# MoE tail rewritten: every expert tile accumulates straight into the output tensor in token-row order, the host does the final reordering, and the on-chip tail with its buffers and semaphores is removed

A Trainium2 kernel in raw Bass, reviewed for correctness before it was run.

## The reference

~~~python
import numpy as np
import jax
import jax.numpy as jnp
def _softmax(x, axis=-1):
    return jax.nn.softmax(x, axis=axis)
def _gelu(x):
    return jax.nn.gelu(x, approximate=True)
def _silu(x):
    return jax.nn.silu(x)
def _sigmoid(x):
    return jax.nn.sigmoid(x)
def _layernorm(x, axis=-1, eps=1e-05):
    m = jnp.mean(x, axis=axis, keepdims=True)
    v = jnp.var(x, axis=axis, keepdims=True)
    return (x - m) / jnp.sqrt(v + eps)
def _scatter_add(tgt, idx, src, axis=0):
    return tgt.at[idx].add(src)
def _segment_sum(src, seg, n):
    return jax.ops.segment_sum(src, seg, n)
kernel_name = 'mk_metaformer_d1_conv_nchw2048_r4_f9501d'
def setup_inputs(seed: int=0):
    np.random.seed(seed)
    _w = jnp.asarray
    def _rec_inputs():
        import jax
        import jax.numpy as jnp
        _gk = jax.random.key(seed)
        x = -0.0003929 + 0.9999 * jax.random.normal(jax.random.fold_in(_gk, 1), (4, 512, 16, 32), jnp.float32)
        return x
    x = _rec_inputs()
    def _L0_conv_setup():
        import jax, jax.numpy as jnp
        import numpy as np
        B, L, H, D = (4, 512, 16, 32)
        KERNEL_SIZES = (3, 7, 15)
        C = H * D
        def _causal_dwconv(x_flat, w):
            k = w.shape[-1]
            return jax.lax.conv_general_dilated(x_flat, w, window_strides=(1,), padding=[(k - 1, 0)], dimension_numbers=('NCH', 'OIH', 'NCH'), feature_group_count=x_flat.shape[1])
        key = jax.random.key(seed)
        k0, k1, k2, k3, k4 = jax.random.split(key, 5)
        x = jax.random.normal(k0, (B, L, H, D), dtype=jnp.float32)
        w3 = jax.random.normal(k1, (C, 1, 3), dtype=jnp.float32) * 0.02
        w7 = jax.random.normal(k2, (C, 1, 7), dtype=jnp.float32) * 0.02
        w15 = jax.random.normal(k3, (C, 1, 15), dtype=jnp.float32) * 0.02
        bound = 1.0 / np.sqrt(3 * D)
        w_mix = jax.random.uniform(k4, (D, 3 * D), dtype=jnp.float32, minval=-bound, maxval=bound)
        return {'x': x, 'w3': w3, 'w7': w7, 'w15': w15, 'w_mix': w_mix}
    _L0_conv_all = _L0_conv_setup()
    _L0_conv_in = {k: v for k, v in _L0_conv_all.items() if k in ('w3', 'w7', 'w15', 'w_mix')}
    del _L0_conv_all
    def _L0_ffn_setup():
        import jax, jax.numpy as jnp
        import numpy as np
        NUM_EXPERTS = 8
        TOP_K = 2
        FFN_DIM = 512
        HIDDEN_DIM = 1024
        key = jax.random.key(seed)
        k0, k1, k2, k3, k4 = jax.random.split(key, 5)
        scale = 0.02
        return {'hidden_states': jax.random.normal(k0, (2, 256, FFN_DIM), dtype=jnp.float32), 'gate_w': jax.random.normal(k1, (NUM_EXPERTS, FFN_DIM), dtype=jnp.float32) * scale, 'w1': jax.random.normal(k2, (NUM_EXPERTS, FFN_DIM, HIDDEN_DIM), dtype=jnp.float32) * scale, 'w2': jax.random.normal(k3, (NUM_EXPERTS, HIDDEN_DIM, FFN_DIM), dtype=jnp.float32) * scale, 'w3': jax.random.normal(k4, (NUM_EXPERTS, FFN_DIM, HIDDEN_DIM), dtype=jnp.float32) * scale}
    _L0_ffn_all = _L0_ffn_setup()
    _L0_ffn_in = {k: v for k, v in _L0_ffn_all.items() if k in ('gate_w', 'w1', 'w2', 'w3')}
    del _L0_ffn_all
    return {'x': x, 'L0_conv_w3': _L0_conv_in['w3'], 'L0_conv_w7': _L0_conv_in['w7'], 'L0_conv_w15': _L0_conv_in['w15'], 'L0_conv_w_mix': _L0_conv_in['w_mix'], 'L0_ffn_gate_w': _L0_ffn_in['gate_w'], 'L0_ffn_w1': _L0_ffn_in['w1'], 'L0_ffn_w2': _L0_ffn_in['w2'], 'L0_ffn_w3': _L0_ffn_in['w3']}
def reference(x, L0_conv_w3, L0_conv_w7, L0_conv_w15, L0_conv_w_mix, L0_ffn_gate_w, L0_ffn_w1, L0_ffn_w2, L0_ffn_w3):
    import jax
    import jax.numpy as jnp
    def _L0_conv_ref(x, w3, w7, w15, w_mix):
        import jax, jax.numpy as jnp
        import numpy as np
        B, L, H, D = (4, 512, 16, 32)
        KERNEL_SIZES = (3, 7, 15)
        C = H * D
        def _causal_dwconv(x_flat, w):
            k = w.shape[-1]
            return jax.lax.conv_general_dilated(x_flat, w, window_strides=(1,), padding=[(k - 1, 0)], dimension_numbers=('NCH', 'OIH', 'NCH'), feature_group_count=x_flat.shape[1])
        b, l, h, d = x.shape
        n_scales = 3
        x_flat = x.reshape(b, l, h * d).transpose(0, 2, 1)
        outs = [_causal_dwconv(x_flat, w) for w in (w3, w7, w15)]
        y = jnp.concatenate(outs, axis=1)
        y = y.reshape(b, h, n_scales * d, l).transpose(0, 3, 1, 2)
        return jnp.einsum('blhm,dm->blhd', y, w_mix)
    def _L0_ffn_ref(hidden_states, gate_w, w1, w2, w3):
        import jax, jax.numpy as jnp
        import numpy as np
        NUM_EXPERTS = 8
        TOP_K = 2
        FFN_DIM = 512
        HIDDEN_DIM = 1024
        origin_shape = hidden_states.shape
        x = hidden_states.reshape(-1, FFN_DIM)
        n_tokens = x.shape[0]
        router_logits = x @ gate_w.T
        routing_probs = jax.nn.softmax(router_logits.astype(jnp.float32), axis=-1)
        topk_w, topk_idx = jax.lax.top_k(routing_probs, TOP_K)
        topk_w = topk_w / jnp.sum(topk_w, axis=-1, keepdims=True)
        topk_w = topk_w.astype(x.dtype)
        token_ids = jnp.arange(n_tokens)[:, None]
        full_w = jnp.zeros((n_tokens, NUM_EXPERTS), dtype=x.dtype)
        full_w = full_w.at[token_ids, topk_idx].add(topk_w)
        h = jax.nn.silu(jnp.einsum('nf,efh->enh', x, w1)) * jnp.einsum('nf,efh->enh', x, w3)
        y = jnp.einsum('enh,ehf->enf', h, w2)
        out = jnp.einsum('enf,ne->nf', y, full_w)
        return out.reshape(origin_shape)
    def _gn(v, G=32, eps=1e-05):
        B_, C_, H_, W_ = v.shape
        g = v.reshape(B_, G, C_ // G, H_, W_)
        m = jnp.mean(g, axis=(2, 3, 4), keepdims=True)
        s = jnp.var(g, axis=(2, 3, 4), keepdims=True)
        return ((g - m) / jnp.sqrt(s + eps)).reshape(v.shape)
    def _ln_c(v, eps=1e-06):
        m = jnp.mean(v, axis=1, keepdims=True)
        s = jnp.var(v, axis=1, keepdims=True)
        return (v - m) / jnp.sqrt(s + eps)
    def _ln_t(v, eps=1e-05):
        m = jnp.mean(v, axis=-1, keepdims=True)
        s = jnp.var(v, axis=-1, keepdims=True)
        return (v - m) / jnp.sqrt(s + eps)
    def _to_tokens(v):
        B_, C_, H_, W_ = v.shape
        return v.reshape(B_, C_, H_ * W_).transpose(0, 2, 1)
    def _from_tokens(t, like):
        B_, C_, H_, W_ = like.shape
        return t.transpose(0, 2, 1).reshape(B_, C_, H_, W_)
    x = x + _L0_conv_ref(_ln_c(x), L0_conv_w3, L0_conv_w7, L0_conv_w15, L0_conv_w_mix)
    t = _to_tokens(x)
    t = t + _L0_ffn_ref(_ln_t(t), L0_ffn_gate_w, L0_ffn_w1, L0_ffn_w2, L0_ffn_w3)
    x = _from_tokens(t, x)
    return x
_drawn_inputs = setup_inputs
def setup_inputs(seed=0):
    import zlib
    import numpy as np
    out = dict(_drawn_inputs(seed))
    spreads = {}
    factors = {'L0_conv_w3': 4.47, 'L0_conv_w7': 3.127}
    for name, (base, spread) in spreads.items():
        noise = np.random.default_rng([zlib.crc32(name.encode()), seed]).standard_normal(out[name].shape)
        drawn = base * np.exp(spread * noise) if base else spread * noise
        out[name] = jnp.asarray(drawn.astype(out[name].dtype))
    for name, factor in factors.items():
        out[name] = (out[name] * factor).astype(out[name].dtype)
    return out
~~~

## The kernel before

This version passed the check below.

Parts that the change does not touch are left out, as marked.

~~~python
from contextlib import ExitStack
import concourse.bass as bass
from concourse import mybir
F32 = mybir.dt.float32
F32R = mybir.dt.float32r
I32 = mybir.dt.int32
ALU = mybir.AluOpType
ACT = mybir.ActivationFunctionType
AX_X = mybir.AxisListType.X
P = 128
NB = 4
L = 512
C = 512
NQ = L // P
D = 32
NBLK = C // D
TAPS = (3, 7, 15)
NS = len(TAPS)
LAGS = tuple(NQ * -(-(k + NQ - 1) // NQ) for k in TAPS)
PAD = max(LAGS) // NQ - 1
CHUNKS = NS * max(LAGS) // NQ
WB = 3
XB = 4
NG = C // P
NT = NB * NG
E = 8
TILES = NT * 2 + E - 1
SLOT_TILES = 2 * -(-(TILES + 2) // 2)
POOL_UNITS = 4
UNITS = 6
TOKENS = NT * P
EPS_C = 1e-6
EPS_T = 1e-5
def metaformer(nc, x, w3c, w7c, w15c, w_mix, gate_w, w1, w2, w3, out):
    taps_dram = (w3c, w7c, w15c)
    x_nat = x.rearrange("b (i q) h w -> b i q (h w)", q=NQ)
    out_nat = out.rearrange("b (i q) h w -> b i q (h w)", q=NQ)
    def raw_src(e, k):
        if k < 4:
            w = (w1, w3)[k % 2]
            cols = slice(512 * (k // 2), 512 * (k // 2) + 512)
            return w[bass.ds(e, 1), :, cols].rearrange("e (i q) n -> i (e q) n", q=NQ)
        rows = slice(512 * (k - 4), 512 * (k - 4) + 512)
        return w2[bass.ds(e, 1), rows, :].rearrange("e (c p) n -> p (e c) n", p=P)
    with ExitStack() as ctx:
        def sb(name, shape, dt=F32, c=ctx):
            return c.enter_context(nc.sbuf_tensor(name, shape, dt))
        def sem(name):
            return ctx.enter_context(nc.semaphore(name))
        xn_dram = nc.dram_tensor("xn_rows", [TOKENS, L], F32, kind="Internal").ap()
        acc_dram = nc.dram_tensor("acc_rows", [TOKENS + P, L], F32, kind="Internal").ap()
        ident = sb("ident", [P, P])
        below = sb("below", [P, P])
        ones = sb("ones", [P, P])
        iota = sb("iota", [P, P])
        thresholds = sb("thresholds", [P, 16])
        rank8 = sb("rank8", [P, E])
        earlier = sb("earlier", [P, E, E])
        tokid = sb("tokid", [P, NT])
        spare = sb("spare", [P, SLOT_TILES])
        src_i = sb("src_i", [P, SLOT_TILES], I32)
        dst_i = sb("dst_i", [P, SLOT_TILES], I32)
        slot_gate = sb("slot_gate", [P, SLOT_TILES])
        gather_at = sb("gather_at", [P, 1], I32)
        add_at = sb("add_at", [P, 1], I32)
        tile_expert = sb("tile_expert", [1, TILES], I32)
        tiles_before = sb("tiles_before", [1, 1], I32)
        last_at = sb("last_at", [P, NT])
        tile_last = sb("tile_last", [1, TILES], I32)
        with ExitStack() as s:
            X = sb("X", [P, NB, NBLK, NQ, D], c=s)
        with ExitStack() as s:
            ex = sb("ex", [P, NT, E], c=s)
            base = sb("base", [P, NT, E], c=s)
            picked = sb("picked", [P, 2, NT, E], c=s)
            small = sb("small", [P, 6, 2 * NT], c=s)
            over = sb("over", [P, E, 16], c=s)
            ntile, end, start_t = (sb(n, [P, E], c=s) for n in ("ntile", "end", "start_t"))
            upto = sb("upto", [P, E, E], c=s)
            passed = sb("passed", [1, SLOT_TILES, E], c=s)
            te = sb("te", [1, 3, SLOT_TILES], c=s)
            number, empty, final, last_number = (sb(n, [P, SLOT_TILES], c=s)
                                                 for n in ("number", "empty", "final", "last_number"))
            last_token = sb("last_token", [P, 2], c=s)
            sl_i = sb("sl_i", [P, 3, 2 * NT], I32, c=s)
            sl_f = sb("sl_f", [P, 2, 2 * NT], c=s)
            gate_hi = sb("gate_hi", [P, 2 * NT], F32R, c=s)
            gate_lo = sb("gate_lo", [P, 2 * NT], c=s)
            hot = sb("hot", [P, 2 * NT, SLOT_TILES], c=s)
            hot_token = sb("hot_token", [P, 2 * NT, SLOT_TILES], F32R, c=s)
            hot_gate = sb("hot_gate", [P, 2 * NT, 2, SLOT_TILES], F32R, c=s)
        with ExitStack() as s:
            ot = sb("ot", [P, NB, NQ, C], c=s)
        sb("held1", [P, NB * NBLK * P])
        with ExitStack() as s:
            xc = sb("xc", [P, 2, NQ, P], c=s)
            xnT = sb("xnT", [P, 2, NQ, P], c=s)
            xs = sb("xs", [P, NBLK, NB, PAD + P], c=s)
            xs_hi = sb("xs_hi", [P, NBLK, NB, PAD + P], F32R, c=s)
            wc = sb("wc", [P, WB, CHUNKS * P], c=s)
            wc_hi = sb("wc_hi", [P, WB, CHUNKS * P], F32R, c=s)
            taps = [sb(f"taps{n}", [P, NBLK, v], c=s) for n, v in enumerate(LAGS)]
# ... lines 103 to 105 left out
        with ExitStack() as s:
# ... lines 107 to 110 left out
            mix4 = sb("mix4", [D, NS, NQ, D], c=s)
        with ExitStack() as s:
            sb("held_xc", [P, 4 * NQ * P], c=s)
            xs_lo = sb("xs_lo", [P, NBLK, NB, PAD + P], F32R, c=s)
            sb("held_xs_hi", [P, NBLK, NB, PAD + P], c=s)
            wc_lo = sb("wc_lo", [P, WB, CHUNKS * P], F32R, c=s)
        with ExitStack() as s:
            w_lo = sb("w_lo", [P, UNITS, 4, 512], F32R, c=s)
            w_hi = sb("w_hi", [P, UNITS, 4, 512], F32R, c=s)
            w_raw = sb("w_raw", [P, UNITS, 4, 512], c=s)
        with ExitStack() as s:
            sb("held_halves", [P, 2 * UNITS * 4 * 512], c=s)
            rows = sb("rows", [P, NB, NG, L], c=s)
            last_hot = sb("last_hot", [P, NT * P], F32R, c=s)
        sb("held2", [P, 3 * UNITS * 4 * 512])
        with ExitStack() as s:
            cs = sb("cs", [P, 8, NB, P], c=s)
            xnb = sb("xnb", [P, XB, NQ, P], c=s)
            masks = sb("masks", [P, 2, NT, E], c=s)
            running = sb("running", [P, NT + 1, E], c=s)
            logits = sb("logits", [P, NT, E], c=s)
            counts = sb("counts", [P, 2, NT, E], c=s)
            top1 = sb("top1", [P, NT], c=s)
            rest, sel = (sb(n, [P, NT // 2, E], c=s) for n in ("rest", "sel"))
            top2, pick = (sb(n, [P, NT // 2], c=s) for n in ("top2", "pick"))
        with ExitStack() as s:
            sb("held_cs", [P, (NB * 8 + XB * NQ) * P], c=s)
            bn6 = sb("bn6", [P, NBLK, 6], c=s)
            mom = sb("mom", [P, 2, 6, NBLK], c=s)
        with ExitStack() as s:
            row_hot = sb("row_hot", [P, 2 * NT, P], F32R, c=s)
        with ExitStack() as s:
            hT_hi = sb("hT_hi", [P, 2, 4, P], F32R, c=s)
            hT_lo = sb("hT_lo", [P, 2, 4, P], F32R, c=s)
            y = sb("y", [P, L], c=s)
            y_hi = sb("y_hi", [P, NQ, P], F32R, c=s)
            y_lo = sb("y_lo", [P, NQ, P], F32R, c=s)
            sb("held_row_hot", [P, 512], c=s)
            xg = sb("xg", [P, NQ, P], c=s)
            xT_hi = sb("xT_hi", [P, NQ, P], F32R, c=s)
            xT_lo = sb("xT_lo", [P, NQ, P], F32R, c=s)
            h = sb("h", [P, 2, 512], c=s)
        sb("held3", [P, 7104])
        gateT = sb("gateT", [P, NQ, E])
        st6 = sb("st6", [P, 6])
        mv = sb("mv", [P, 2])
        rstd_t = sb("rstd_t", [P, 1])
        B = [ctx.enter_context(nc.psum_tensor(f"bank{n}", [P, 512], F32)) for n in range(8)]
# ... lines 159 to 183 left out
        src_ready, tables_ready, gate_ready = sem("src_ready"), sem("tables_ready"), sem("gate_ready")
        raw_in = [sem(f"raw_in{k}") for k in range(UNITS)]
        hi_ready = [sem(f"hi_ready{k}") for k in range(UNITS)]
        lo_ready = [sem(f"lo_ready{k}") for k in range(UNITS)]
        xg_in, xg_ps, xT_hi_out, xT_lo_out = sem("xg_in"), sem("xg_ps"), sem("xT_hi_out"), sem("xT_lo_out")
        unit_done = sem("unit_done")
        silu_out, h_out, hT_ps, hT_hi_out, hT_lo_out = (sem("silu_out"), sem("h_out"), sem("hT_ps"),
                                                        sem("hT_hi_out"), sem("hT_lo_out"))
        y_out, y_st = sem("y_out"), sem("y_st")
        all_added = sem("all_added")
        rows_in = [sem(f"rows_in{b}") for b in range(NB)]
        y_hi_out, y_lo_out, last_hot_ready = sem("y_hi_out"), sem("y_lo_out"), sem("last_hot_ready")
        rows_ps, out_st = sem("rows_ps"), sem("out_st")
        ot_out = [sem("ot_out_act"), sem("ot_out_dve")]
        CONSTS = 8
        STEPS = NBLK + 7
        BATCHES = ((0, 4), (4, 8), (8, NT))
        def counted_at(i):
            return {BATCHES[g][1] + 7: g for g in range(len(BATCHES) - 1)}.get(i)
        def gb(n):
            return n // NB, n % NB
        def tokens(n):
            g, b = gb(n)
# ... lines 207 to 210 left out
        def high_half(eng, e, k):
            eng.wait_ge(raw_in[k], (e + 1) * 16)
            eng.activation(w_hi[:, k, :, :], w_raw[:, UNITS - 1 - k, :, :], ACT.Copy).then_inc(hi_ready[k], 1)
        def low_half(eng, e, k):
            eng.wait_ge(hi_ready[k], e + 1)
            eng.tensor_tensor(w_lo[:, k, :, :], w_raw[:, UNITS - 1 - k, :, :], w_hi[:, k, :, :],
                              ALU.subtract).then_inc(lo_ready[k], 1)
        def taps_view(n):
            at = NBLK * sum(TAPS[:n])
# ... lines 220 to 224 left out
        def wc_low(eng, i):
            cols = slice(0, head_columns(i))
            eng.wait_ge(wc_hi_out, i + 1)
            eng.tensor_tensor(wc_lo[:, i % WB, cols], wc[:, i % WB, cols], wc_hi[:, i % WB, cols],
                              ALU.subtract).then_inc(wc_lo_out, 1)
        def to_blocks(eng, copy, c):
            eng.wait_ge(x_in[c], 16 * NB)
            for b in range(NB):
                copy(X[:, b, 4 * c:4 * c + 4, :, :],
                     xin[:, c % 2, b, :, :].rearrange("p q (k d) -> p k q d", d=D)).then_inc(x_blocks[c], 1)
        def x_low(eng, c):
            eng.wait_ge(xs_hi_out, c + 1)
            blocks = slice(4 * c, 4 * c + 4)
            eng.tensor_tensor(xs_lo[:, blocks, :, :], xs[:, blocks, :, :], xs_hi[:, blocks, :, :],
                              ALU.subtract).then_inc(xs_lo_out if c < NG - 1 else last_lo_out, 1)
        OB = 6
        EARLY = 5
        block = ctx.enter_context(nc.Block())
        @block.sync
        def _(sp):
            for c in range(NG):
                if c >= 2:
                    sp.wait_ge(x_blocks[c - 2], NB)
                for b in range(NB):
                    sp.dma_start(xin[:, c % 2, b, :, :], x_nat[b][:, :, P * c:P * c + P]).then_inc(x_in[c], 16)
            def load_unit(e, k):
                sp.dma_start(w_raw[:, UNITS - 1 - k, :, :], raw_src(e, k)).then_inc(raw_in[k], 16)
            for c in range(2, NG):
                sp.wait_ge(x_blocks[c], NB)
            sp.wait_ge(mom_ps, 2 * NG)
            for k in range(UNITS):
                if k == 2:
                    sp.wait_ge(xnT_ps, NT)
                load_unit(0, k)
            with sp.Fori(1, E) as e:
                for k in range(UNITS):
                    sp.wait_ge(lo_ready[k], e)
                    load_unit(e, k)
            sp.wait_ge(tables_ready, 1)
            before = sp.value_load(tiles_before[0:1, 0:1], min_val=E - 1, max_val=TILES - 1)
            for k in range(UNITS):
                sp.wait_ge(lo_ready[k], E)
            sp.wait_ge(y_st, before * 16)
            for b in range(NB):
                sp.dma_start(rows[:, b, :, :], acc_dram[C * b:C * b + C, :].rearrange("(g p) l -> p g l", p=P)
                             ).then_inc(rows_in[b], 16)
            for m in range(NB * 2):
                for part in ot_out:
                    sp.wait_ge(part, m + 1)
                b, q = m // 2, 2 * (m % 2)
                sp.dma_start(out_nat[b][:, q:q + 2, :], ot[:, b, q:q + 2, :]).then_inc(out_st, 16)
            sp.wait_ge(out_st, 16 * NB * 2)
            sp.wait_ge(all_added, 1)
        @block.gpsimd
        def _(pool):
            steps = [0]
            def then_next(ins):
                steps[0] += 1
                ins.then_inc(pool_step, 1)
                pool.wait_ge(pool_step, steps[0])
            for n in range(NS):
# ... lines 286 to 299 left out
            flat = dict(allow_small_or_imprecise_dtypes=True)
            pool.iota(iota[:], pattern=[[1, P]], base=0, channel_multiplier=0, **flat).then_inc(consts, 1)
            pool.iota(thresholds[:], pattern=[[P, 16]], base=0, channel_multiplier=0, **flat).then_inc(consts, 1)
            pool.iota(rank8[:], pattern=[[-1, E]], base=E, channel_multiplier=0, **flat).then_inc(consts, 1)
            pool.iota(spare[:], pattern=[[0, SLOT_TILES]], base=TOKENS + 1, channel_multiplier=1,
                      **flat).then_inc(consts, 1)
            pool.iota(tokid[:], pattern=[[P, NG], [C, NB]], base=1, channel_multiplier=1, **flat).then_inc(consts, 1)
            def multiply_taps(i):
                if i >= WB:
# ... lines 309 to 337 left out
            def gather(index):
                pool.indirect_dma_start(
                    out=xg[:].rearrange("p q i -> p (q i)"), out_offset=None, in_=xn_dram,
                    in_offset=bass.IndirectOffsetOnAxis(ap=index, axis=0)).then_inc(xg_in, 16)
            def pool_tile(t, t1, t2, added, following):
                last = pool.value_load(tile_last[0:1, bass.ds(t, 1)], min_val=0, max_val=1)
# ... lines 344 to 352 left out
                gather(gather_at[:, 0:1])
                pool.wait_ge(y_out, t1)
                pool.wait_ge(tables_ready, 1)
                pool.tensor_copy(add_at[:], dst_i[:, bass.ds(t, 1)]).then_inc(add_index, 1)
                pool.wait_ge(spare_st, 16)
                pool.wait_ge(add_index, t1)
                pool.indirect_dma_start(
                    out=acc_dram, out_offset=bass.IndirectOffsetOnAxis(ap=add_at[:, 0:1], axis=0),
                    in_=y[:], in_offset=None, compute_op=ALU.add).then_inc(y_st, 16)
                pool.wait_ge(y_st, added)
            for n in range(XB):
                pool.wait_ge(xn_st[n], 16 * NT // XB)
            for b in range(NB):
                pool.wait_ge(acc_st[b], 16 * NG)
            pool.wait_ge(src_ready, 1)
            gather(src_i[:, 0:1])
# ... lines 369 to 371 left out
            gather(gather_at[:, 0:1])
            pool.wait_ge(tables_ready, 1)
            pool_tile(0, 1, 2, 16, 1)
            with pool.Fori(1, TILES) as t:
# ... lines 376 to 381 left out
        def _(act):
# ... lines 383 to 396 left out
            def x_turned(c):
                for b in range(NB):
                    act.wait_ge(xt_ps0, NB * c + b + 1)
                    act.activation(xs[:, 4 * c:4 * c + 4, b, PAD:], B[2 + b][:].rearrange("p (k i) -> p k i", i=P),
                                   ACT.Copy).then_inc(xs_out, 1)
            def deviation(c):
                act.wait_ge(var_in, c + 1)
                act.activation(mom[:, c % 2, 3, :], mom[:, c % 2, 3, :], ACT.Sqrt).then_inc(sd_out, 1)
            def x_high(c):
                act.wait_ge(xs_norm, c + 1)
                blocks = slice(4 * c, 4 * c + 4)
                act.activation(xs_hi[:, blocks, :, :], xs[:, blocks, :, :], ACT.Copy).then_inc(xs_hi_out, 1)
            def wc_high(i):
                cols = slice(0, head_columns(i))
                act.wait_ge(wc_ready, i + 1)
                act.activation(wc_hi[:, i % WB, cols], wc[:, i % WB, cols], ACT.Copy).then_inc(wc_hi_out, 1)
            def convolved(i):
                act.wait_ge(conv_ps, i + 1)
                if i >= 8:
                    act.wait_ge(ct_ps, 4 * (i // 4 - 1))
                act.activation(cs[:, i % 8, :, :], B[i % 2][:].rearrange("p (b i) -> p b i", i=P),
                               ACT.Copy).then_inc(conv_out, 1)
            x_turned(0)
            wc_high(0)
# ... lines 421 to 440 left out
            for i in range(2, STEPS):
# ... lines 442 to 444 left out
                if 0 <= n < NT:
                    act.wait_ge(tok_ps, n + 1)
                    act.activation(tokens(n), B[4 + n % 2][:], ACT.Copy).then_inc(tok_out, 1)
                    act.wait_ge(tok_out, n + 1)
                    act.dma_start(acc_dram[P * col(n):P * col(n) + P, :], tokens(n)).then_inc(acc_st[n % NB], 16)
                    if n == 0:
                        act.dma_start(acc_dram[TOKENS:, :], tokens(0)).then_inc(spare_st, 16)
                    act.wait_ge(var_in, NG + n + 1)
                    act.activation(rstd_t[:], rstd_t[:], ACT.Sqrt).then_inc(sd_out, 1)
                n = i - 6
                if 0 <= n < NT:
# ... lines 456 to 459 left out
                    if n >= 2:
                        act.wait_ge(logit_ps, n - 1)
                    act.activation(xnT[:, n % 2, :, :].rearrange("p q i -> p (q i)"), B[6][:], ACT.Copy).then_inc(xnT_out, 1)
                if 5 <= i + WB < NBLK:
                    wc_high(i + WB)
# ... lines 465 to 468 left out
            act.wait_ge(xg_ps, 1)
            act.activation(xT_hi[:], B[6][:].rearrange("p (q i) -> p q i", i=P), ACT.Copy).then_inc(xT_hi_out, 1)
            def act_tile(t, following):
                last = act.value_load(tile_last[0:1, bass.ds(t, 1)], min_val=0, max_val=1)
                def next_expert(*ks):
                    with act.If_ne(last.val, 0):
                        for k in ks:
                            act.wait_ge(unit_done, t * UNITS + (k + 1))
                            high_half(act, following, k)
                def silu(j):
                    act.wait_ge(unit_done, t * UNITS + (2 * j + 1))
                    act.activation(h[:, j, :], B[2 * j][:], ACT.Silu).then_inc(silu_out, 1)
                def hi(j):
                    act.wait_ge(hT_ps, t * 2 + (j + 1))
                    act.activation(hT_hi[:, j, :, :], B[4 + j][:].rearrange("p (c n) -> p c n", n=P),
                                   ACT.Copy).then_inc(hT_hi_out, 1)
                silu(0)
                next_expert(0, 1)
# ... lines 487 to 490 left out
                act.activation(xT_hi[:], B[6][:].rearrange("p (q i) -> p q i", i=P),
                               ACT.Copy).then_inc(xT_hi_out, 1)
                hi(1)
                next_expert(3, 4)
                act.wait_ge(unit_done, t * UNITS + UNITS)
                if isinstance(t, int):
                    act.wait_ge(gate_ready, 1)
                else:
                    act.wait_ge(y_st, t * 16)
                act.activation(y[:].rearrange("p (q i) -> p q i", i=P), B[7][:].rearrange("p (i q) -> p q i", q=NQ),
                               ACT.Copy, scale=slot_gate[:, bass.ds(t, 1)]).then_inc(y_out, 1)
                act.wait_ge(y_out, t + 1)
                act.activation(y_hi[:], y[:].rearrange("p (q i) -> p q i", i=P), ACT.Copy).then_inc(y_hi_out, 1)
                next_expert(5)
            act.wait_ge(tables_ready, 1)
            act_tile(0, 1)
            with act.Fori(1, TILES) as t:
                live = act.value_load(tile_expert[0:1, bass.ds(t, 1)], min_val=0, max_val=E)
                with act.If_ne(live.val, 0):
                    act_tile(t, live)
                    act.nop()
            for m in range(0, NB * NQ, 2):
                act.wait_ge(rows_ps, m + 1)
                act.activation(ot[:, m // NQ, m % NQ, :], B[m % OB][:], ACT.Copy).then_inc(ot_out[0], 1)
        @block.tensor
        def _(pe):
            pe.wait_ge(consts, 1)
            pe.wait_ge(mix4_ready, 1)
            for j in range(NS):
                pe.transpose(B[5][:, D * j:D * j + D], mix4[:, j, :, :].rearrange("d q m -> d (q m)"), ident[0:D, 0:D])
            for q in range(NQ):
                ins = pe.transpose(B[5][:, P + E * q:P + E * q + E], gatew[:, q::NQ], ident[0:E, 0:E])
            ins.then_inc(small_ps, 1)
            pe.wait_ge(copies_ready, 1)
# ... lines 525 to 529 left out
            def moments(c):
                for k in range(2):
                    pe.wait_ge(mom_ready, 2 * c + k + 1)
                    pe.matmul(B[6 + k][:, NBLK * c:NBLK * c + NBLK], same[:], mom[:, c % 2, (0, 4)[k], :],
                              start=True, stop=True).then_inc(mom_ps, 1)
            pe.wait_ge(pool_step, 6)
            def turn_x(c):
# ... lines 537 to 544 left out
            def conv(i):
                parts = [(blk, d) for n, blk, _ in head_parts(i) for d in range(LAGS[n] // NQ)]
                quarters = max(p[0] for p in parts) // 4 + 1
                pe.wait_ge(xs_lo_out, min(quarters, NG - 1))
                if quarters == NG:
                    pe.wait_ge(last_lo_out, 1)
# ... lines 551 to 649 left out
            def pe_tile(t, split):
                def up(k):
                    pe.wait_ge(lo_ready[k], split)
                    for c in range(4):
                        ins = product(k, xT_hi[:, c, :], xT_lo[:, c, :], k, c, c == 0, c == 3)
# ... lines 655 to 673 left out
                turn_tokens(t + 2)
                pe.wait_ge(lo_ready[4], split)
                pe.wait_ge(hT_lo_out, t * 2 + 1)
                if not isinstance(t, int):
                    pe.wait_ge(y_out, t)
                down(0, (0,))
                turn_h(1)
                down(0, (1, 2, 3)).then_inc(unit_done, 1)
                pe.wait_ge(lo_ready[5], split)
                pe.wait_ge(hT_lo_out, t * 2 + 2)
                down(1, range(4)).then_inc(unit_done, 1)
            turn_tokens(1)
            pe_tile(0, 1)
            pe.wait_ge(tables_ready, 1)
            with pe.Fori(1, TILES) as t:
                split = pe.value_load(tile_expert[0:1, bass.ds(t, 1)], min_val=0, max_val=E)
                with pe.If_ne(split.val, 0):
                    pe_tile(t, split)
            def turn_rows(m):
                b, q = divmod(m, NQ)
                pe.wait_ge(rows_in[b], 16)
                if m >= OB:
                    pe.wait_ge(ot_out[m % 2], (m - OB) // 2 + 1)
                for g in range(NG):
                    pe.matmul(B[m % OB][:, P * g:P * g + P], rows[:, b, g, P * q:P * q + P], ident[:],
                              is_transpose=True, start=(g == 0), stop=False)
            def add_last(m):
                b, q = divmod(m, NQ)
                pe.matmul(B[m % OB][:], y_hi[:, q, :], last_hot[:, C * b:C * b + C], start=False, stop=False)
                ins = pe.matmul(B[m % OB][:], y_lo[:, q, :], last_hot[:, C * b:C * b + C], start=False, stop=True)
                ins.then_inc(rows_ps, 1)
            for m in range(4):
                turn_rows(m)
            pe.wait_ge(y_lo_out, 1)
            for m in range(NB * NQ):
                if m % NQ == 0:
                    pe.wait_ge(last_hot_ready, m // NQ + 1)
                add_last(m)
                if m + 4 < NB * NQ:
                    turn_rows(m + 4)
        @block.vector
        def _(dve):
            steps = [0]
            def then_next(ins):
                steps[0] += 1
                ins.then_inc(dve_step, 1)
                dve.wait_ge(dve_step, steps[0])
            dve.wait_ge(consts, 1)
            dve.tensor_copy(copies[:], ident[0:D, 0:D].unsqueeze(1).broadcast_to([D, NQ, D])).then_inc(copies_ready, 1)
            dve.wait_ge(small_in, 32)
            dve.tensor_copy(mix4[:], mixw[:].rearrange("d (j m) -> d j m", j=NS).unsqueeze(2)
# ... lines 725 to 730 left out
            def row_moments(c):
# ... lines 732 to 738 left out
                then_next(dve.tensor_tensor(dm, bn6[:, :, 1], bn6[:, :, 4], ALU.subtract))
                dve.tensor_scalar(mean, mean, 0.5, None, ALU.mult).then_inc(mom_ready, 1)
                dve.tensor_tensor(var, bn6[:, :, 2], bn6[:, :, 5], ALU.add)
                then_next(dve.tensor_tensor(dm, dm, dm, ALU.mult))
                then_next(dve.scalar_tensor_tensor(out=var, in0=dm, scalar=P / 4.0, in1=var, op0=ALU.mult, op1=ALU.add))
            def second_moment(c):
# ... lines 745 to 749 left out
                dve.scalar_tensor_tensor(out=moment(c, 4), in0=var, scalar=1.0 / P, in1=dev,
                                         op0=ALU.mult, op1=ALU.add).then_inc(mom_ready, 1)
            def variance(c):
                dve.wait_ge(mom_ps, 2 * c + 2)
                dve.tensor_scalar(moment(c, 3), B[7][:, NBLK * c:NBLK * c + NBLK], EPS_C, None,
                                  ALU.add).then_inc(var_in, 1)
            def normalise(c):
                dev, mean_all = moment(c, 3), moment(c, 5)
# ... lines 758 to 805 left out
            for i in range(EARLY - WB, STEPS):
# ... lines 807 to 809 left out
                if 0 <= n < NT:
# ... lines 811 to 814 left out
                    dve.tensor_tensor(xc[:, n % 2, :, :].rearrange("p q (k d) -> p k q d", d=D),
                                      B[2 + n % 2][:].rearrange("p (k q d) -> p k q d", q=NQ, d=D),
                                      X[:, b, 4 * g:4 * g + 4, :, :], ALU.add).then_inc(resid, 1)
                n = i - 5
                if 0 <= n < NT:
                    dve.wait_ge(tok_out, n + 1)
                    then_next(dve.bn_stats(st6[:], tokens(n)))
                    then_next(dve.bn_aggr(mv[:], st6[:]))
                    dve.tensor_scalar(rstd_t[:], mv[:, 1:2], EPS_T, None, ALU.add).then_inc(var_in, 1)
                    dve.wait_ge(sd_out, NG + n + 1)
                    then_next(dve.reciprocal(rstd_t[:], rstd_t[:]))
                    if n >= XB:
                        dve.wait_ge(xn_st[n % XB], 16 * (n // XB))
                        dve.wait_ge(xnT_ps, n + 1 - XB)
                    dve.tensor_scalar(xnb[:, n % XB, :, :].rearrange("p q i -> p (q i)"), tokens(n), mv[:, 0:1], rstd_t[:],
                                      ALU.subtract, ALU.mult).then_inc(xn_ready, 1)
                n = i - 7
                if 0 <= n < NT:
# ... lines 833 to 840 left out
            for b in range(2):
                dve.wait_ge(acc_st[b], 16 * NG)
            cnt = running[:, NT, :]
            then_next(dve.tensor_tensor(over[:], cnt.unsqueeze(2).broadcast_to([P, E, 16]),
# ... lines 845 to 859 left out
            def hot_rows(k):
                pairs = slice(8 * k, 8 * k + 8)
                dve.tensor_tensor(row_hot[:, pairs, :], iota[:].unsqueeze(1).broadcast_to([P, 8, P]),
                                  sl_f[:, 1, pairs].unsqueeze(2).broadcast_to([P, 8, P]), ALU.is_equal).then_inc(rows_hot, 1)
            for b in range(2, NB):
                dve.wait_ge(acc_st[b], 16 * NG)
            for j in range(2):
                pairs = slice(NT * j, NT * j + NT)
# ... lines 868 to 875 left out
            then_next(dve.tensor_tensor(passed[:], iota[0:1, 0:SLOT_TILES].unsqueeze(2).broadcast_to([1, SLOT_TILES, E]),
                                        end[0:1, :].unsqueeze(1).broadcast_to([1, SLOT_TILES, E]), ALU.is_ge))
            expert, live, following = (te[:, k, :] for k in range(3))
            then_next(dve.tensor_reduce(expert, passed[:], AX_X, ALU.add))
            dve.wait_ge(slot_ps, 1)
            dve.tensor_scalar(src_i[:], B[2][:, 0:SLOT_TILES], 1.0, 0.0, ALU.subtract, ALU.max).then_inc(src_ready, 1)
            dve.tensor_copy(number[:], B[2][:, 0:SLOT_TILES])
            dve.tensor_scalar(live, expert, float(E), None, ALU.is_lt)
            then_next(dve.tensor_scalar(following, expert, 1.0, None, ALU.add))
            dve.tensor_tensor(tile_expert[:], following[:, 0:TILES], live[:, 0:TILES], ALU.mult)
            dve.tensor_scalar(expert, expert, float(E - 1), None, ALU.min)
            then_next(dve.tensor_scalar(last_token[:, 0:1], end[:, E - 1:E], 1.0, None, ALU.subtract))
            dve.tensor_copy(tiles_before[:], last_token[0:1, 0:1])
            dve.tensor_tensor(tile_last[:], expert[:, 1:TILES + 1], expert[:, 0:TILES], ALU.subtract)
            then_next(dve.tensor_scalar(final[:], iota[:, 0:SLOT_TILES], last_token[:, 0:1], None, ALU.is_equal))
            dve.tensor_scalar(empty[:], number[:], 0.0, None, ALU.is_equal)
            then_next(dve.tensor_tensor(last_number[:], final[:], number[:], ALU.mult))
            dve.tensor_tensor(empty[:], empty[:], final[:], ALU.max)
            then_next(dve.tensor_reduce(last_token[:, 1:2], last_number[:], AX_X, ALU.add))
            dve.tensor_tensor(number[:], number[:], last_number[:], ALU.subtract)
            then_next(dve.tensor_tensor(empty[:], empty[:], spare[:], ALU.mult))
            then_next(dve.tensor_scalar(last_token[:, 1:2], last_token[:, 1:2], 1.0, None, ALU.subtract))
            dve.tensor_scalar(last_at[:], thresholds[:, 0:NT], last_token[:, 1:2], -1.0, ALU.subtract, ALU.mult)
            dve.scalar_tensor_tensor(out=dst_i[:], in0=number[:], scalar=-1.0, in1=empty[:],
                                     op0=ALU.add, op1=ALU.add).then_inc(tables_ready, 1)
            def xT_rest(n):
                dve.wait_ge(xT_hi_out, n)
                dve.tensor_tensor(xT_lo[:], B[6][:].rearrange("p (q i) -> p q i", i=P), xT_hi[:],
                                  ALU.subtract).then_inc(xT_lo_out, 1)
            dve.tensor_tensor(ex[:], logits[:],
                              top1[:].unsqueeze(2).broadcast_to([P, NT, E]), ALU.subtract).then_inc(ex_in, 1)
            total, rsum, psum2 = (small[:, k, 0:NT] for k in range(3))
            pk, gate = (small[:, k, :] for k in (3, 4))
# ... lines 909 to 925 left out
            def dve_tile(t, following):
# ... lines 927 to 931 left out
                def gate_up(j):
                    dve.wait_ge(silu_out, t * 2 + (j + 1))
                    dve.wait_ge(unit_done, t * UNITS + (2 * j + 2))
                    dve.tensor_tensor(h[:, j, :], B[2 * j + 1][:], h[:, j, :], ALU.mult).then_inc(h_out, 1)
                def rest_of_hT(j):
                    dve.wait_ge(hT_hi_out, t * 2 + (j + 1))
                    dve.tensor_tensor(hT_lo[:, j, :, :], B[4 + j][:].rearrange("p (c n) -> p c n", n=P),
                                      hT_hi[:, j, :, :], ALU.subtract).then_inc(hT_lo_out, 1)
                gate_up(0)
                next_expert(0)
# ... lines 942 to 948 left out
            dve.wait_ge(gate_ps, 1)
            then_next(dve.tensor_copy(slot_gate[:], B[5][:, SLOT_TILES:2 * SLOT_TILES]))
            dve.tensor_tensor(slot_gate[:], slot_gate[:], B[5][:, 0:SLOT_TILES], ALU.add).then_inc(gate_ready, 1)
            dve_tile(0, 1)
            with dve.Fori(1, TILES) as t:
                live = dve.value_load(tile_expert[0:1, bass.ds(t, 1)], min_val=0, max_val=E)
                with dve.If_ne(live.val, 0):
                    dve_tile(t, live)
                    dve.nop()
            before = dve.value_load(tiles_before[0:1, 0:1], min_val=E - 1, max_val=TILES - 1)
            dve.wait_ge(y_hi_out, before + 1)
            dve.tensor_tensor(y_lo[:], y[:].rearrange("p (q i) -> p q i", i=P), y_hi[:], ALU.subtract).then_inc(y_lo_out, 1)
            for k in range(UNITS):
                dve.wait_ge(lo_ready[k], E)
            for k in range(NT):
                ins = dve.tensor_scalar(last_hot[:, P * k:P * k + P], iota[:], last_at[:, k:k + 1], None, ALU.is_equal)
                if k % NG == NG - 1:
                    ins.then_inc(last_hot_ready, 1)
            for m in range(1, NB * NQ, 2):
                dve.wait_ge(rows_ps, m + 1)
                dve.tensor_copy(ot[:, m // NQ, m % NQ, :], B[m % OB][:]).then_inc(ot_out[1], 1)
_INS = ["x", "L0_conv_w3", "L0_conv_w7", "L0_conv_w15", "L0_conv_w_mix", "L0_ffn_gate_w",
        "L0_ffn_w1", "L0_ffn_w2", "L0_ffn_w3"]
def kernel(**inputs):
    import numpy as _np
    import concourse.bacc as _bacc
    from concourse import mybir as _mybir
    from concourse.bass_utils import run_bass_kernel_spmd as _run
    nc = _bacc.Bacc("TRN2", target_bir_lowering=False, num_devices=1)
    arrays, args = {}, []
    for name in _INS:
        a = _np.ascontiguousarray(inputs[name])
        arrays[f"in_{name}"] = a
        args.append(nc.dram_tensor(f"in_{name}", a.shape, _mybir.dt.from_np(a.dtype), kind="ExternalInput").ap())
    args.append(nc.dram_tensor("out_x", inputs["x"].shape, F32, kind="ExternalOutput").ap())
    metaformer(nc, *args)
    r = _run(nc, [arrays], core_ids=[0])
    return r.results[0]["out_x"]
~~~

## The change

The kernel used to accumulate expert outputs in an internal DRAM tensor, reload it, transpose it on TensorE, fold in the last tile through a one-hot matmul and store the result in the input layout. This version makes the external output itself the `[TOKENS + P, L]` accumulator, so the last tile is scatter-added like every other tile. The host drops the spare rows and permutes the rest to NCHW. The buffers, table columns and semaphores that served only the old tail are deleted.

~~~diff
--- before.py
+++ after.py
@@ -33,9 +33,8 @@
 EPS_T = 1e-5
 def metaformer(nc, x, w3c, w7c, w15c, w_mix, gate_w, w1, w2, w3, out):
     taps_dram = (w3c, w7c, w15c)
     x_nat = x.rearrange("b (i q) h w -> b i q (h w)", q=NQ)
-    out_nat = out.rearrange("b (i q) h w -> b i q (h w)", q=NQ)
     def raw_src(e, k):
         if k < 4:
             w = (w1, w3)[k % 2]
             cols = slice(512 * (k // 2), 512 * (k // 2) + 512)
@@ -47,9 +46,9 @@
             return c.enter_context(nc.sbuf_tensor(name, shape, dt))
         def sem(name):
             return ctx.enter_context(nc.semaphore(name))
         xn_dram = nc.dram_tensor("xn_rows", [TOKENS, L], F32, kind="Internal").ap()
-        acc_dram = nc.dram_tensor("acc_rows", [TOKENS + P, L], F32, kind="Internal").ap()
+        acc_dram = out
         ident = sb("ident", [P, P])
         below = sb("below", [P, P])
         ones = sb("ones", [P, P])
         iota = sb("iota", [P, P])
@@ -63,10 +62,8 @@
         slot_gate = sb("slot_gate", [P, SLOT_TILES])
         gather_at = sb("gather_at", [P, 1], I32)
         add_at = sb("add_at", [P, 1], I32)
         tile_expert = sb("tile_expert", [1, TILES], I32)
-        tiles_before = sb("tiles_before", [1, 1], I32)
-        last_at = sb("last_at", [P, NT])
         tile_last = sb("tile_last", [1, TILES], I32)
         with ExitStack() as s:
             X = sb("X", [P, NB, NBLK, NQ, D], c=s)
         with ExitStack() as s:
@@ -78,20 +75,16 @@
             ntile, end, start_t = (sb(n, [P, E], c=s) for n in ("ntile", "end", "start_t"))
             upto = sb("upto", [P, E, E], c=s)
             passed = sb("passed", [1, SLOT_TILES, E], c=s)
             te = sb("te", [1, 3, SLOT_TILES], c=s)
-            number, empty, final, last_number = (sb(n, [P, SLOT_TILES], c=s)
-                                                 for n in ("number", "empty", "final", "last_number"))
-            last_token = sb("last_token", [P, 2], c=s)
+            number, empty = (sb(n, [P, SLOT_TILES], c=s) for n in ("number", "empty"))
             sl_i = sb("sl_i", [P, 3, 2 * NT], I32, c=s)
             sl_f = sb("sl_f", [P, 2, 2 * NT], c=s)
             gate_hi = sb("gate_hi", [P, 2 * NT], F32R, c=s)
             gate_lo = sb("gate_lo", [P, 2 * NT], c=s)
             hot = sb("hot", [P, 2 * NT, SLOT_TILES], c=s)
             hot_token = sb("hot_token", [P, 2 * NT, SLOT_TILES], F32R, c=s)
             hot_gate = sb("hot_gate", [P, 2 * NT, 2, SLOT_TILES], F32R, c=s)
-        with ExitStack() as s:
-            ot = sb("ot", [P, NB, NQ, C], c=s)
         sb("held1", [P, NB * NBLK * P])
         with ExitStack() as s:
             xc = sb("xc", [P, 2, NQ, P], c=s)
             xnT = sb("xnT", [P, 2, NQ, P], c=s)
@@ -117,12 +110,8 @@
         with ExitStack() as s:
             w_lo = sb("w_lo", [P, UNITS, 4, 512], F32R, c=s)
             w_hi = sb("w_hi", [P, UNITS, 4, 512], F32R, c=s)
             w_raw = sb("w_raw", [P, UNITS, 4, 512], c=s)
-        with ExitStack() as s:
-            sb("held_halves", [P, 2 * UNITS * 4 * 512], c=s)
-            rows = sb("rows", [P, NB, NG, L], c=s)
-            last_hot = sb("last_hot", [P, NT * P], F32R, c=s)
         sb("held2", [P, 3 * UNITS * 4 * 512])
         with ExitStack() as s:
             cs = sb("cs", [P, 8, NB, P], c=s)
             xnb = sb("xnb", [P, XB, NQ, P], c=s)
@@ -142,10 +131,8 @@
         with ExitStack() as s:
             hT_hi = sb("hT_hi", [P, 2, 4, P], F32R, c=s)
             hT_lo = sb("hT_lo", [P, 2, 4, P], F32R, c=s)
             y = sb("y", [P, L], c=s)
-            y_hi = sb("y_hi", [P, NQ, P], F32R, c=s)
-            y_lo = sb("y_lo", [P, NQ, P], F32R, c=s)
             sb("held_row_hot", [P, 512], c=s)
             xg = sb("xg", [P, NQ, P], c=s)
             xT_hi = sb("xT_hi", [P, NQ, P], F32R, c=s)
             xT_lo = sb("xT_lo", [P, NQ, P], F32R, c=s)
@@ -190,12 +177,8 @@
         silu_out, h_out, hT_ps, hT_hi_out, hT_lo_out = (sem("silu_out"), sem("h_out"), sem("hT_ps"),
                                                         sem("hT_hi_out"), sem("hT_lo_out"))
         y_out, y_st = sem("y_out"), sem("y_st")
         all_added = sem("all_added")
-        rows_in = [sem(f"rows_in{b}") for b in range(NB)]
-        y_hi_out, y_lo_out, last_hot_ready = sem("y_hi_out"), sem("y_lo_out"), sem("last_hot_ready")
-        rows_ps, out_st = sem("rows_ps"), sem("out_st")
-        ot_out = [sem("ot_out_act"), sem("ot_out_dve")]
         CONSTS = 8
         STEPS = NBLK + 7
         BATCHES = ((0, 4), (4, 8), (8, NT))
         def counted_at(i):
@@ -236,9 +219,8 @@
             eng.wait_ge(xs_hi_out, c + 1)
             blocks = slice(4 * c, 4 * c + 4)
             eng.tensor_tensor(xs_lo[:, blocks, :, :], xs[:, blocks, :, :], xs_hi[:, blocks, :, :],
                               ALU.subtract).then_inc(xs_lo_out if c < NG - 1 else last_lo_out, 1)
-        OB = 6
         EARLY = 5
         block = ctx.enter_context(nc.Block())
         @block.sync
         def _(sp):
@@ -259,22 +241,8 @@
             with sp.Fori(1, E) as e:
                 for k in range(UNITS):
                     sp.wait_ge(lo_ready[k], e)
                     load_unit(e, k)
-            sp.wait_ge(tables_ready, 1)
-            before = sp.value_load(tiles_before[0:1, 0:1], min_val=E - 1, max_val=TILES - 1)
-            for k in range(UNITS):
-                sp.wait_ge(lo_ready[k], E)
-            sp.wait_ge(y_st, before * 16)
-            for b in range(NB):
-                sp.dma_start(rows[:, b, :, :], acc_dram[C * b:C * b + C, :].rearrange("(g p) l -> p g l", p=P)
-                             ).then_inc(rows_in[b], 16)
-            for m in range(NB * 2):
-                for part in ot_out:
-                    sp.wait_ge(part, m + 1)
-                b, q = m // 2, 2 * (m % 2)
-                sp.dma_start(out_nat[b][:, q:q + 2, :], ot[:, b, q:q + 2, :]).then_inc(out_st, 16)
-            sp.wait_ge(out_st, 16 * NB * 2)
             sp.wait_ge(all_added, 1)
         @block.gpsimd
         def _(pool):
             steps = [0]
@@ -498,21 +466,16 @@
                 else:
                     act.wait_ge(y_st, t * 16)
                 act.activation(y[:].rearrange("p (q i) -> p q i", i=P), B[7][:].rearrange("p (i q) -> p q i", q=NQ),
                                ACT.Copy, scale=slot_gate[:, bass.ds(t, 1)]).then_inc(y_out, 1)
-                act.wait_ge(y_out, t + 1)
-                act.activation(y_hi[:], y[:].rearrange("p (q i) -> p q i", i=P), ACT.Copy).then_inc(y_hi_out, 1)
                 next_expert(5)
             act.wait_ge(tables_ready, 1)
             act_tile(0, 1)
             with act.Fori(1, TILES) as t:
                 live = act.value_load(tile_expert[0:1, bass.ds(t, 1)], min_val=0, max_val=E)
                 with act.If_ne(live.val, 0):
                     act_tile(t, live)
                     act.nop()
-            for m in range(0, NB * NQ, 2):
-                act.wait_ge(rows_ps, m + 1)
-                act.activation(ot[:, m // NQ, m % NQ, :], B[m % OB][:], ACT.Copy).then_inc(ot_out[0], 1)
         @block.tensor
         def _(pe):
             pe.wait_ge(consts, 1)
             pe.wait_ge(mix4_ready, 1)
@@ -688,30 +651,8 @@
             with pe.Fori(1, TILES) as t:
                 split = pe.value_load(tile_expert[0:1, bass.ds(t, 1)], min_val=0, max_val=E)
                 with pe.If_ne(split.val, 0):
                     pe_tile(t, split)
-            def turn_rows(m):
-                b, q = divmod(m, NQ)
-                pe.wait_ge(rows_in[b], 16)
-                if m >= OB:
-                    pe.wait_ge(ot_out[m % 2], (m - OB) // 2 + 1)
-                for g in range(NG):
-                    pe.matmul(B[m % OB][:, P * g:P * g + P], rows[:, b, g, P * q:P * q + P], ident[:],
-                              is_transpose=True, start=(g == 0), stop=False)
-            def add_last(m):
-                b, q = divmod(m, NQ)
-                pe.matmul(B[m % OB][:], y_hi[:, q, :], last_hot[:, C * b:C * b + C], start=False, stop=False)
-                ins = pe.matmul(B[m % OB][:], y_lo[:, q, :], last_hot[:, C * b:C * b + C], start=False, stop=True)
-                ins.then_inc(rows_ps, 1)
-            for m in range(4):
-                turn_rows(m)
-            pe.wait_ge(y_lo_out, 1)
-            for m in range(NB * NQ):
-                if m % NQ == 0:
-                    pe.wait_ge(last_hot_ready, m // NQ + 1)
-                add_last(m)
-                if m + 4 < NB * NQ:
-                    turn_rows(m + 4)
         @block.vector
         def _(dve):
             steps = [0]
             def then_next(ins):
@@ -882,21 +823,12 @@
             dve.tensor_copy(number[:], B[2][:, 0:SLOT_TILES])
             dve.tensor_scalar(live, expert, float(E), None, ALU.is_lt)
             then_next(dve.tensor_scalar(following, expert, 1.0, None, ALU.add))
             dve.tensor_tensor(tile_expert[:], following[:, 0:TILES], live[:, 0:TILES], ALU.mult)
-            dve.tensor_scalar(expert, expert, float(E - 1), None, ALU.min)
-            then_next(dve.tensor_scalar(last_token[:, 0:1], end[:, E - 1:E], 1.0, None, ALU.subtract))
-            dve.tensor_copy(tiles_before[:], last_token[0:1, 0:1])
+            then_next(dve.tensor_scalar(expert, expert, float(E - 1), None, ALU.min))
             dve.tensor_tensor(tile_last[:], expert[:, 1:TILES + 1], expert[:, 0:TILES], ALU.subtract)
-            then_next(dve.tensor_scalar(final[:], iota[:, 0:SLOT_TILES], last_token[:, 0:1], None, ALU.is_equal))
-            dve.tensor_scalar(empty[:], number[:], 0.0, None, ALU.is_equal)
-            then_next(dve.tensor_tensor(last_number[:], final[:], number[:], ALU.mult))
-            dve.tensor_tensor(empty[:], empty[:], final[:], ALU.max)
-            then_next(dve.tensor_reduce(last_token[:, 1:2], last_number[:], AX_X, ALU.add))
-            dve.tensor_tensor(number[:], number[:], last_number[:], ALU.subtract)
+            then_next(dve.tensor_scalar(empty[:], number[:], 0.0, None, ALU.is_equal))
             then_next(dve.tensor_tensor(empty[:], empty[:], spare[:], ALU.mult))
-            then_next(dve.tensor_scalar(last_token[:, 1:2], last_token[:, 1:2], 1.0, None, ALU.subtract))
-            dve.tensor_scalar(last_at[:], thresholds[:, 0:NT], last_token[:, 1:2], -1.0, ALU.subtract, ALU.mult)
             dve.scalar_tensor_tensor(out=dst_i[:], in0=number[:], scalar=-1.0, in1=empty[:],
                                      op0=ALU.add, op1=ALU.add).then_inc(tables_ready, 1)
             def xT_rest(n):
                 dve.wait_ge(xT_hi_out, n)
@@ -954,20 +886,8 @@
                 live = dve.value_load(tile_expert[0:1, bass.ds(t, 1)], min_val=0, max_val=E)
                 with dve.If_ne(live.val, 0):
                     dve_tile(t, live)
                     dve.nop()
-            before = dve.value_load(tiles_before[0:1, 0:1], min_val=E - 1, max_val=TILES - 1)
-            dve.wait_ge(y_hi_out, before + 1)
-            dve.tensor_tensor(y_lo[:], y[:].rearrange("p (q i) -> p q i", i=P), y_hi[:], ALU.subtract).then_inc(y_lo_out, 1)
-            for k in range(UNITS):
-                dve.wait_ge(lo_ready[k], E)
-            for k in range(NT):
-                ins = dve.tensor_scalar(last_hot[:, P * k:P * k + P], iota[:], last_at[:, k:k + 1], None, ALU.is_equal)
-                if k % NG == NG - 1:
-                    ins.then_inc(last_hot_ready, 1)
-            for m in range(1, NB * NQ, 2):
-                dve.wait_ge(rows_ps, m + 1)
-                dve.tensor_copy(ot[:, m // NQ, m % NQ, :], B[m % OB][:]).then_inc(ot_out[1], 1)
 _INS = ["x", "L0_conv_w3", "L0_conv_w7", "L0_conv_w15", "L0_conv_w_mix", "L0_ffn_gate_w",
         "L0_ffn_w1", "L0_ffn_w2", "L0_ffn_w3"]
 def kernel(**inputs):
     import numpy as _np
@@ -979,8 +899,9 @@
     for name in _INS:
         a = _np.ascontiguousarray(inputs[name])
         arrays[f"in_{name}"] = a
         args.append(nc.dram_tensor(f"in_{name}", a.shape, _mybir.dt.from_np(a.dtype), kind="ExternalInput").ap())
-    args.append(nc.dram_tensor("out_x", inputs["x"].shape, F32, kind="ExternalOutput").ap())
+    args.append(nc.dram_tensor("out_x", (TOKENS + P, L), F32, kind="ExternalOutput").ap())
     metaformer(nc, *args)
     r = _run(nc, [arrays], core_ids=[0])
-    return r.results[0]["out_x"]
+    rows = r.results[0]["out_x"][:TOKENS].reshape(NB, C, NQ, P)
+    return _np.ascontiguousarray(rows.transpose(0, 3, 2, 1)).reshape(inputs["x"].shape)
~~~

## The check

The check is the build for the chip, then a run in the instruction-level simulator with its race detector on. The run must end, and the outputs must be finite and agree with the reference within bounds. The ways it can end:

A. it passes
B. a data race: two accesses to the same memory (SBUF, PSUM or DRAM) that nothing orders, a PSUM bank conflict among them
C. a semaphore race: a wait that different increments can meet, or an increment or clear that is not ordered with a wait and can change what the wait sees
D. deadlock or hang: instructions wait on each other for ever, whether the build finds the cycle, the simulator stops, or the run times out
E. NaN or inf turns up in an output or on the way
F. wrong values: finite, but they differ from the reference by more than the check allows
G. a read of memory that was never written or still holds another tile's data, or an access out of bounds
H. the build refuses the kernel: no space, an operand or instruction that the hardware rules do not allow, or a check of the builder such as low-precision accumulation
I. the chip stops the program with an error

## The review, before the run

**Output layout: safe.** Accumulator rows are `b*C + c`, and columns are `q*128 + i` for feature `l = 4*i + q`. `reshape(NB, C, NQ, P)` followed by `transpose(0, 3, 2, 1)` gives `[b, i, q, c]`, which is the input layout.

**Destination table: safe.** `number` keeps the last tile's tokens. Empty slots get `0 - 1 + (TOKENS + 1 + p) = TOKENS + p`, inside the `TOKENS + P` rows. The spare rows are still seeded by `acc_dram[TOKENS:, :]`.

**DVE table chain: safe.** `expert` is clamped under `then_next` before `tile_last` reads it. `empty` is waited on after each step, and `number` settled earlier.

**Semaphores: safe in the code shown.** The waits on `rows_in`, `rows_ps`, `ot_out`, `y_hi_out`, `last_hot_ready` and `out_st` go away together with their increments. `y` is still guarded by `y_out` (Pool) and by `y_st` at `t * 16` (ACT). SP ends on `all_added`, whose producer is in unchanged code, and Pool waits on `y_st` after each add.

**First overlay region (X and tables): safe.** The table buffers total 7066 words, under `held1` at 8192. They shift within the space of X.

**Weight region: safe.** `rows` and `last_hot` vanish, and `held2` still covers 36864 words.

**Third overlay region: least trusted.** `row_hot` is `2*NT*P = 32*128 = 4096` words per partition from the region's base. The next stack starts at the same base. Offsets in words:

- Before: `hT_hi` 0, `hT_lo` 1024, `y` 2048, `y_hi` 2560, `y_lo` 3072, `held_row_hot` 3584–4096, `xg` 4096, `xT_hi` 4608, `xT_lo` 5120, `h` 5632–6656.
- After: `y` 2048, `held_row_hot` 2560–3072, `xg` 3072–3584, `xT_hi` 3584–4096, `xT_lo` 4096, `h` 4608–5632.

The pad `sb("held_row_hot", [P, 512], c=s)` used to put `xg` exactly past `row_hot`. It was not enlarged when 1024 words before it were deleted. So `xg` now covers `row_hot` pairs 24–27, and `xT_hi` covers pairs 28–31.

Is `row_hot` dead by then? It feeds the slot matmul (`slot_ps`). The gate tables have the same one-hot structure: `B[5][:, 0:2*SLOT_TILES]` has row-by-slot shape, so its contraction with `hot_gate` needs the same `row_hot`. The gates are computed on DVE after the `ex_in` step, which comes after both `src_ready` and `tables_ready`. The gate matmul therefore runs well after `src_ready`.

The first gather is `pool.wait_ge(src_ready, 1)` then `gather(src_i[:, 0:1])`. Its other visible waits are `xn_st` and `acc_st`; none concerns `gate_ps`. So the DMA writes `xg` while the PE still has to read `row_hot[:, 24:28, :]`.

The PE code around the gate matmul is hidden, so both placements matter:

- If it precedes `turn_tokens(1)`, the first gather's write is unordered with its reads.
- If it follows, the first gather is ordered but has already destroyed pairs 24–27. The second gather and ACT's `xT_hi` write are then released by the first transpose, so the second gather can overlap the gate reads.

No placement leaves the gates intact. With race checking on, the DMA write against the PE read should be reported before the output comparison. If it were missed, the gates of the last pairs would be wrong. The data would still be finite.

`hT_hi`, `hT_lo` and `y` also lie over `row_hot`, as they did before. `y` waits for `gate_ready`, and the others kept their offsets and order.

`held3` at 7104 words still covers everything, so space is not an issue.

Chances: A 4%, B 84%, C 1%, D 2%, E 1%, F 6%, G 1%, H 1%, I 0%.

Forecast: B

## The result

The version read memory that it had not written, or went out of bounds.

~~~text
RuntimeError: Attempt to read data for sbuf tensor row_hot (id: 85) accessed memory that's potentially conflicting with
  - xg (line 46, 
~~~

## The repair

A later version passed the same check. Against the failing version:

~~~diff
--- before.py
+++ after.py
@@ -126,19 +126,19 @@
             sb("held_cs", [P, (NB * 8 + XB * NQ) * P], c=s)
             bn6 = sb("bn6", [P, NBLK, 6], c=s)
             mom = sb("mom", [P, 2, 6, NBLK], c=s)
         with ExitStack() as s:
             row_hot = sb("row_hot", [P, 2 * NT, P], F32R, c=s)
         with ExitStack() as s:
             hT_hi = sb("hT_hi", [P, 2, 4, P], F32R, c=s)
             hT_lo = sb("hT_lo", [P, 2, 4, P], F32R, c=s)
             y = sb("y", [P, L], c=s)
-            sb("held_row_hot", [P, 512], c=s)
+            sb("held_row_hot", [P, 1536], c=s)
             xg = sb("xg", [P, NQ, P], c=s)
             xT_hi = sb("xT_hi", [P, NQ, P], F32R, c=s)
             xT_lo = sb("xT_lo", [P, NQ, P], F32R, c=s)
             h = sb("h", [P, 2, 512], c=s)
         sb("held3", [P, 7104])
         gateT = sb("gateT", [P, NQ, E])
         st6 = sb("st6", [P, 6])
         mv = sb("mv", [P, 2])
         rstd_t = sb("rstd_t", [P, 1])
~~~

## Why

**The fault.** One stack of the region holds `row_hot = sb("row_hot", [P, 2 * NT, P], F32R, c=s)`. That is 32 × 128 = 4096 words per partition, starting at the region's base.

The next stack starts at the same base. It relies on the pad `sb("held_row_hot", [P, 512], c=s)` to start `xg` where `row_hot` ends. Offsets in words:

| | before | failing | repaired |
|---|---|---|---|
| `y` ends | 2560 | 2560 | 2560 |
| `y_hi`, `y_lo` | 2560–3584 | gone | gone |
| pad | 3584–4096 | 2560–3072 | 2560–4096 |
| `xg` | 4096–4608 | 3072–3584 | 4096–4608 |
| `xT_hi` | 4608–5120 | 3584–4096 | 4608–5120 |

Deleting `y_hi` and `y_lo` took away 1024 words, and the pad stayed at 512. `xg` therefore slid down onto pairs 24–27 of `row_hot` (3072/128 = 24), and `xT_hi` onto pairs 28–31.

**The order of events.** Vector waits for `slot_ps`, writes `src_i` and increments `src_ready`. Pool passes `pool.wait_ge(src_ready, 1)` and issues `gather(src_i[:, 0:1])`, whose target is `xg`. No wait shown before that gather concerns the gates.

Vector meanwhile still has to finish the tables and the gate arithmetic that starts at `ex`. Only after that does it reach `dve.wait_ge(gate_ps, 1)`. The matmul that fills `B[5]` for the gates presumably reads `row_hot` in that stretch. The refusal fits the gather having put `xg` data in the bytes by then.

The message agrees: a read through the name `row_hot` met bytes that it calls potentially conflicting with `xg`. "line 46" is the shared `nc.sbuf_tensor` call in `sb`, so it points at where the buffer was made and not at the access.

**The repair.** One line changed: `sb("held_row_hot", [P, 1536], c=s)`. Since 2560 + 1536 = 4096, `xg`, `xT_hi`, `xT_lo` and `h` return to the offsets they had in the passing version. `h` ends at 5632 + 1024 = 6656, within the 7104 words of `held3`.

This cures the fault, because `xg` and `xT_hi` no longer share a byte with `row_hot`. No wait was needed or added. The rest of the change stands in the version that passed: the output as accumulator, the host permutation, the shorter table chain and the removed tail.

`hT_hi`, `hT_lo` and `y` still lie over `row_hot` in all three versions. Their offsets did not change, so they play no part; `y` is held back by `act.wait_ge(gate_ready, 1)` in the first tile.

**Not settled.** The instruction that made the refused read is not named, and the gate matmul's code is left out above. That it is this matmul is inferred: `slot_ps` is complete before `src_ready`, so the slot matmul is ruled out, and no other later reader of `row_hot` is in the code shown. The message is cut off after `xg`, so it does not show whether `xT_hi` had also written by then. Whether some semaphore happens to order the gather against the gate reads is not shown either; an order that puts the gather first would not help, since that write destroys the data.

## On a chip

Very likely harmful, though not run on a chip: the gather puts token rows into the same bytes, so any gate matmul that reads pairs 24–27 afterwards would contract with token data in place of one-hot rows and produce wrong gates without an error. If the reads happened to come first, the result could still be right. This rests on the code's offsets and on the absence, in the code shown, of a wait between the gather and the gate matmul.

## The review in hindsight

The review found the cause: it computed both layouts, saw that the pad "was not enlarged when 1024 words before it were deleted", and named `xg` over pairs 24–27. It chose B and gave G 1%.

The step that went wrong is "With race checking on, the DMA write against the PE read should be reported before the output comparison." It assumed that the race detector would be the first check to object. It did not consider that the simulator also refuses a read of bytes that another buffer has taken over.

Its own second case, the gather that "has already destroyed pairs 24–27", describes exactly such a read. The code also favours that order. In the code shown, the last wait before the gather is `src_ready`, while the gates come after the rest of the table chain and the arithmetic that begins at `ex`, so the write is likely to land first.

"No placement leaves the gates intact" claims too much. In its first case the two are unordered, and the reads could come first.

## What to carry to other kernels

When buffers are deleted from a hand-made overlay, add up the offsets of everything behind them again. A pad with a literal size was worked out for the buffers that stood before it, and here it had to grow by at least the words removed. For each new overlap, compare the last read of the old buffer with the earliest write that the new buffer's waits allow; if the write can land first, the data is lost, and the simulator can refuse the read of taken-over bytes, ahead of or in place of a race report.
